# A change to a kernel

A Trainium2 kernel in Tile for eight cores. Each change is traced through the code before it is run; then its result is given, and at the end why.

## The inputs

From the reference program:

~~~python
kernel_name = 'mk_audio_tower_d1_tok_audfeat1024_r4_acee5c'
~~~

The reference program's inputs, by name, type and shape, before any split over the cores:

~~~text
x: bfloat16 [128, 125, 256]
L0_tok_Wv: bfloat16 [256, 256]
L0_tok_bv: bfloat16 [256]
L0_tok_Wo: bfloat16 [256, 256]
L0_tok_bo: bfloat16 [256]
L0_tok_decay_w: bfloat16 [32]
L0_attn_log_dt: bfloat16 [256]
L0_attn_log_A_real: bfloat16 [256, 32]
L0_attn_A_imag: bfloat16 [256, 32]
L0_attn_C: bfloat16 [256, 32, 2]
L0_attn_D: bfloat16 [256]
L0_ffn_rW1: bfloat16 [256, 1024]
L0_ffn_rb1: bfloat16 [1024]
L0_ffn_rW2: bfloat16 [1024, 1024]
L0_ffn_rb2: bfloat16 [1024]
L0_ffn_rW3: bfloat16 [1024, 8]
L0_ffn_rb3: bfloat16 [8]
L0_ffn_eW1: bfloat16 [8, 256, 1024]
L0_ffn_eb1: bfloat16 [8, 1024]
L0_ffn_eW2: bfloat16 [8, 1024, 256]
L0_ffn_eb2: bfloat16 [8, 256]
~~~

## The kernel

This version passes the check below.

~~~python
import math
from contextlib import ExitStack
import numpy as np
import concourse.bass as bass
from concourse import mybir
F32 = mybir.dt.float32
F16 = mybir.dt.float16
BF16 = mybir.dt.bfloat16
ALU = mybir.AluOpType
ACT = mybir.ActivationFunctionType
AX = mybir.AxisListType
T_IN = 125
T = 126
D = 256
NB = 16
E = 8
CAP = 19
H = 1024
GB = 4
NG = NB // GB
GT = GB * T
SL = E * CAP
MAGIC = 12582912.0
TWO_PI = 6.2831850
KSC = 512.0
def input_shard_spec():
    ax = ("core_a", "core_b", "hbm")
    return {
        "x": (ax, None, None),
        "L0_attn_log_dt": (ax,),
        "L0_attn_log_A_real": (ax, None),
        "L0_attn_A_imag": (ax, None),
        "L0_attn_C": (ax, None, None),
        "L0_attn_D": (ax,),
    }
def _consts():
    f = np.arange(T) + 0.5
    ang = 2 * np.pi * np.outer(np.arange(T), f) / (2 * T)
    fc, fs = np.cos(ang), -np.sin(ang)
    c16 = np.zeros((128, 2 * 128 + 4 * T), np.float16)
    c16[:, 0:128] = np.eye(128)
    c16[:T, 128:128 + T] = np.triu(np.ones((T, T)), 1)
    c16[:T, 256:] = np.concatenate([fc, fs, fc.T, fs.T], axis=1)
    cf = np.zeros((128, 32 + T), np.float32)
    cf[:, 0:19] = np.arange(CAP) - 1000.0
    cf[:, 19] = -0.5
    cf[:, 20] = math.pi / 2
    for q in range(4):
        cf[32 * q:32 * q + 32, 24 + q] = 1.0
    cf[:, 32:] = np.arange(T)
    sel = np.kron(np.eye(4), np.ones((1, 32)))
    return c16, cf, sel
def kernel(tc, ins, outs):
    nc = tc.nc
    out = outs[0]
    import ml_dtypes
    bf = ml_dtypes.bfloat16
    c16_np, cf_np, sel_np = _consts()
    c_f16 = nc.inline_tensor(c16_np, name="c_f16")
    c_bf = nc.inline_tensor(np.eye(128).astype(bf), name="c_bf")
    c_f = nc.inline_tensor(cf_np, name="c_f")
    c_s = nc.inline_tensor(sel_np.astype(bf), name="c_s")
    c_z = nc.inline_tensor(np.zeros((256,), bf), name="c_z")
    x = ins["x"]
    g_ = lambda k: ins["L0_" + k]
    V = nc.vector
    mult, add, sub = ALU.mult, ALU.add, ALU.subtract
    with (
        tc.sbuf_pool(name="cst", bufs=1) as cp,
        tc.sbuf_pool(name="wrk", bufs=2) as wp,
        tc.psum_pool(name="ps", bufs=1) as pp,
        tc.tile_pool(name="dr", bufs=1, space=bass.MemoryType.DRAM) as dp,
        ExitStack() as late_stack,
    ):
        ph_stack = ExitStack()
        ph = ph_stack.enter_context(tc.sbuf_pool(name="ph", bufs=1))
        def se_ps(shape, dt=F32, name="se"):
            return pp.tile(shape, dt, name=name, tag="se", bufs=4)
        def mm_ps(shape, dt=F32, name="mm"):
            return pp.tile(shape, dt, name=name, tag="mm", bufs=3)
        def tp_ps(shape, dt, name="tp"):
            return pp.tile(shape, dt, name=name, tag="tp", bufs=1)
        ld = nc.sync.dma_start
        la = ph.tile([128, 8], BF16, name="la")
        ai = ph.tile([128, 8], BF16, name="ai")
        cc_ = ph.tile([128, 8, 2], BF16, name="cc_")
        ldt = ph.tile([4, 8], BF16, name="ldt")
        sel = ph.tile([4, 128], BF16, name="sel")
        cfs = cp.tile([128, 32 + T], F32, name="cfs")
        wbuf = dp.tile([288], BF16, name="wbuf")
        wb = wbuf[:]
        w_in = g_("tok_decay_w")
        flat = lambda k, off, dims: bass.AP(g_(k), off, dims)
        zs = c_z[0:125]
        wo = ph.tile([128, 2, D], BF16, name="wo")
        wv = ph.tile([128, 2, D], BF16, name="wv")
        idb = cp.tile([128, 128], BF16, name="idb")
        wt = cp.tile([T_IN, T], BF16, name="wt")
        wtr = ph.tile([T_IN, T], BF16, name="wtr")
        x_sb = ph.tile([T_IN, NB, D], BF16, name="x_sb")
        c16 = cp.tile([128, 256 + 4 * T], F16, name="c16")
        idh = c16[:, 0:128]
        ustr = c16[:, 128:256]
        dft = [c16[:T, 256 + i * T:256 + (i + 1) * T] for i in range(4)]
        rows = ph.tile([1, 640], BF16, name="rows")
        bvc = ph.tile([128, 2], BF16, name="bvc")
        brow = ph.tile([96, 128], BF16, name="brow")
        nc.scalar.dma_start(ldt[:], flat("attn_log_dt", 0, [[1, 4], [4, 8]]))
        ld(sel[:], c_s[:, :])
        nc.scalar.dma_start(la[:], flat("attn_log_A_real", 0, [[1, 128], [128, 8]]))
        ld(cfs[:], c_f[:, :])
        nc.scalar.dma_start(ai[:], flat("attn_A_imag", 0, [[1, 128], [128, 8]]))
        ld(bass.AP(wb.tensor, wb.offset, [[157, 2], [1, 125]]), bass.AP(zs.tensor, 0, [[125, 2], [1, 125]]))
        ld(wbuf[125:157], w_in[:])
        ld(idb[:], c_bf[:, :])
        ld(wo[:], g_("tok_Wo")[:, :].rearrange("(a p) k -> p a k", p=128))
        ld(wv[:], g_("tok_Wv")[:, :].rearrange("(a p) d -> p a d", p=128))
        ld(x_sb[:, 0:GB], x[0:GB].rearrange("b t d -> t b d"))
        nc.scalar.dma_start(wtr[:], bass.AP(wb.tensor, wb.offset + 32, [[1, T_IN], [1, T]]))
        ld(cc_[:], flat("attn_C", 0, [[2, 128], [256, 8], [1, 2]]))
        ld(c16[:], c_f16[:, :])
        gl = nc.gpsimd.dma_start
        gl(bvc[:], g_("tok_bv")[:].rearrange("(a p) -> p a", p=128))
        gl(rows[:, 0:256], g_("tok_bo")[:].unsqueeze(0))
        gl(rows[:, 512:544], w_in[:].unsqueeze(0))
        gl(rows[:, 256:288], g_("attn_D")[:].unsqueeze(0))
        for g in range(1, NG):
            ld(x_sb[:, g * GB:(g + 1) * GB], x[g * GB:(g + 1) * GB].rearrange("b t d -> t b d"))
        ld(rows[:, 544:552], g_("ffn_rb3")[:].unsqueeze(0))
        ld(brow[0:8], g_("ffn_rb1")[:].rearrange("(m p) -> m p", p=128))
        ld(brow[8:16], g_("ffn_rb2")[:].rearrange("(m p) -> m p", p=128))
        ld(brow[16:80], g_("ffn_eb1")[:, :].rearrange("e (m p) -> (e m) p", p=128))
        ld(brow[80:96], g_("ffn_eb2")[:, :].rearrange("e (m p) -> (e m) p", p=128))
        rw1 = cp.tile([128, 2, H], BF16, name="rw1")
        ld(rw1[:], g_("ffn_rW1")[:, :].rearrange("(k p) h -> p k h", p=128))
        rw2 = cp.tile([128, 8, H], BF16, name="rw2")
        rw3 = cp.tile([128, 8, E], BF16, name="rw3")
        ew1 = cp.tile([128, E, 2, H], BF16, name="ew1")
        ew2 = cp.tile([128, E, 8, D], BF16, name="ew2")
        def load_big():
            V.tensor_copy(rw2[0:1, 0, 0:1], ksl[0:1, 0:1])
            for k in range(8):
                ld(rw2[:, k], g_("ffn_rW2")[k * 128:(k + 1) * 128, :])
            ld(rw3[:], g_("ffn_rW3")[:, :].rearrange("(k p) e -> p k e", p=128))
            for e in range(E):
                ld(ew1[:, e], g_("ffn_eW1")[e].rearrange("(k p) h -> p k h", p=128))
                ld(ew2[:, e], g_("ffn_eW2")[e].rearrange("(k p) d -> p k d", p=128))
        ones = cp.tile([1, 128], F16, name="ones")
        V.memset(ones[:], 1.0)
        G = nc.gpsimd
        dtp = se_ps([128, 8], name="dtp")
        nc.tensor.matmul(dtp[:], lhsT=sel[:], rhs=ldt[:], start=True, stop=True)
        sp = ph.tile([128, 28, 8], F32, name="sp")
        cnt = [0]
        def S():
            cnt[0] += 1
            return sp[:, cnt[0] - 1]
        dt, eA, na, b, th, tau = S(), S(), S(), S(), S(), S()
        nc.scalar.activation(dt, dtp[:], ACT.Exp)
        nc.scalar.activation(eA, la[:], ACT.Exp)
        V.tensor_tensor(na, eA, dt, mult)
        V.scalar_tensor_tensor(th, ai[:], 1.0 / (2 * math.pi), dt, mult, mult)
        BIG = [128, 8, T]
        lg_ = cfs[:, 32:32 + T].unsqueeze(1).to_broadcast(BIG)
        bt = lambda nm, d=F32: ph.tile(BIG, d, name=nm)
        th_b, na_b, rr = bt("th_b"), bt("na_b"), bt("rr")
        fr, ab = th_b, rr
        en, cs, sn = bt("en", F16), bt("cs", F16), bt("sn", F16)
        vr, vi = cs, sn
        G.tensor_tensor(na_b[:], na.unsqueeze(2).to_broadcast(BIG), lg_, mult)
        V.tensor_tensor(th_b[:], th.unsqueeze(2).to_broadcast(BIG), lg_, mult)
        nc.scalar.activation(tau, na, ACT.Tanh, scale=0.5)
        fr1, s1, sb_ = S(), S(), S()
        V.tensor_scalar(fr1, th, MAGIC, MAGIC, add, sub)
        V.tensor_scalar(rr[:], th_b[:], MAGIC, MAGIC, add, sub)
        V.tensor_tensor(fr1, th, fr1, sub)
        V.tensor_tensor(fr[:], th_b[:], rr[:], sub)
        woT = ph.tile([128, 2, D], BF16, name="woT")
        wtp = tp_ps([128, 2, D], BF16)
        for a in range(2):
            for k in range(2):
                nc.tensor.transpose(wtp[:, k, a * 128:(a + 1) * 128], wo[:, a, k * 128:(k + 1) * 128], idb[:])
        nc.scalar.copy(woT[:], wtp[:])
        nc.scalar.activation(en[:], na_b[:], ACT.Exp, scale=-1.0)
        V.scalar_tensor_tensor(ab[:], fr[:], -1.0, fr[:], mult, ALU.max)
        wr0 = wtr[:]
        V.tensor_copy(wt[:], bass.AP(wr0.tensor, wr0.offset + T - 1, [list(wr0.ap[0]), [-1, T]]))
        wcp = mm_ps([128, 2, D], name="wcp")
        for dch in range(2):
            for k in range(2):
                nc.tensor.matmul(
                    wcp[:, dch], lhsT=wv[:, k, dch * 128:(dch + 1) * 128], rhs=woT[:, k],
                    start=(k == 0), stop=(k == 1),
                )
        wct = ph.tile([128, 2, D], F16, name="wct")
        bcp = mm_ps([1, D], name="bcp")
        for k in range(2):
            nc.tensor.matmul(bcp[:], lhsT=bvc[:, k:k + 1], rhs=woT[:, k], start=(k == 0), stop=(k == 1))
        nc.scalar.activation(sn[:], fr[:], ACT.Sin, scale=TWO_PI)
        nc.scalar.activation(s1, fr1, ACT.Sin, scale=TWO_PI / 2)
        nc.scalar.activation(sb_, fr1, ACT.Sin, scale=TWO_PI)
        nc.scalar.activation(cs[:], ab[:], ACT.Sin, scale=-TWO_PI, bias=cfs[:, 20:21])
        nc.scalar.copy(wct[:], wcp[:])
        em, ee, zr, zi, t1, t2, t3, t4, den = S(), S(), S(), S(), S(), S(), S(), S(), S()
        cr, ci, wr_, wi_, CR, CI = S(), S(), S(), S(), S(), S()
        V.tensor_scalar(t1, tau, 1.0, None, add)
        V.reciprocal(t1, t1)
        V.scalar_tensor_tensor(em, tau, -2.0, t1, mult, mult)
        V.tensor_scalar(ee, em, 1.0, None, add)
        V.tensor_tensor(den, eA, eA, mult)
        V.tensor_tensor(t3, ai[:], ai[:], mult)
        V.tensor_tensor(den, den, t3, add)
        V.reciprocal(den, den)
        V.tensor_scalar(den, den, 2.0 * KSC, None, mult)
        V.tensor_tensor(cr, cc_[:, :, 0], den, mult)
        V.tensor_tensor(ci, cc_[:, :, 1], den, mult)
        V.tensor_tensor(t2, s1, s1, mult)
        V.tensor_tensor(t2, t2, ee, mult)
        V.scalar_tensor_tensor(zr, t2, -2.0, em, mult, add)
        V.tensor_tensor(zi, ee, sb_, mult)
        V.tensor_tensor(t1, zi, ai[:], mult)
        V.tensor_tensor(t2, zr, eA, mult)
        V.tensor_tensor(wr_, t1, t2, sub)
        V.tensor_tensor(t3, zi, eA, mult)
        V.tensor_tensor(t4, zr, ai[:], mult)
        V.scalar_tensor_tensor(wi_, t3, -1.0, t4, mult, sub)
        V.tensor_tensor(t1, cr, wr_, mult)
        V.tensor_tensor(t2, ci, wi_, mult)
        V.tensor_tensor(CR, t1, t2, sub)
        V.tensor_tensor(t3, cr, wi_, mult)
        V.tensor_tensor(t4, ci, wr_, mult)
        V.scalar_tensor_tensor(CI, t3, -1.0, t4, mult, sub)
        crb = ph.tile([128, 8, 4], F16, name="crb")
        cib = ph.tile([128, 8, 4], F16, name="cib")
        mq = cfs[:, 24:28].unsqueeze(1).to_broadcast([128, 8, 4])
        V.tensor_tensor(crb[:], CR.unsqueeze(2).to_broadcast([128, 8, 4]), mq, mult)
        V.tensor_tensor(cib[:], CI.unsqueeze(2).to_broadcast([128, 8, 4]), mq, mult)
        sw = ph.tile([1, 1], F32, name="sw")
        V.tensor_reduce(sw[:], rows[:, 512:544], AX.X, add)
        bc = ph.tile([1, D], F16, name="bc")
        V.scalar_tensor_tensor(bc[:], bcp[:], sw[:], rows[:, 0:256], mult, add)
        V.tensor_tensor(vi[:], en[:], sn[:], mult)
        V.tensor_tensor(vr[:], en[:], cs[:], mult)
        ksl = ph.tile([T, 64], F16, name="ksl")
        ksa = ph.tile([T, 8, 64], F16, name="ksa")
        ks = ph.tile([T, 2, D], F16, name="ks")
        def k_spectrum():
            ktp = mm_ps([T, 32], name="ktp")
            for hh in range(8):
                o = ktp[:, 4 * hh:4 * hh + 4]
                nc.tensor.matmul(o, lhsT=vr[:, hh], rhs=crb[:, hh], start=True, stop=False)
                nc.tensor.matmul(o, lhsT=vi[:, hh], rhs=cib[:, hh], start=False, stop=True)
            kts = ph.tile([T, 32], F16, name="kts")
            V.tensor_scalar(kts[:], ktp[:], 1.0 / KSC, None, mult)
            V.scalar_tensor_tensor(kts[0:1], ktp[0:1], 1.0 / KSC, rows[:, 256:288], mult, add)
            khp = mm_ps([T, 2, 32], name="khp")
            for c in range(2):
                nc.tensor.matmul(khp[:, c], lhsT=dft[c], rhs=kts[:], start=True, stop=True)
            V.tensor_scalar(ksl[:], khp[:].rearrange("p c h -> p (c h)"), 1.0 / T, None, mult)
            with tc.collective(replica_groups=[list(range(8))], shared_outs=[ksa[:]], sems=1) as cc:
                cc.remote_dma_broadcast_einops(ksa[:], ksl[:], remote_sem=cc.sems[0], repeat="R p f -> S p R f")
                cc.wait_inc(cc.sems[0], 16, acquire=[ksa[:]])
        def ks_merge():
            V.tensor_copy(ks[:].rearrange("p c (r h) -> p c r h", r=8), ksa[:].rearrange("p r (c h) -> p c r h", c=2))
        bia = cp.tile([128, 96], F32, name="bia")
        nb1 = cp.tile([128, E, 8], F32, name="nb1")
        b1h = cp.tile([128, E, 8], F16, name="b1h")
        rb3 = cp.tile([1, GB, E], F16, name="rb3")
        def biases():
            btp = tp_ps([128, 96], BF16)
            nc.tensor.transpose(btp[:], brow[:], idb[:96, :96])
            nc.scalar.copy(bia[:], btp[:])
            G.tensor_scalar(nb1[:].rearrange("p e m -> p (e m)"), bia[:, 16:80], -1.0, None, mult)
            G.tensor_copy(b1h[:].rearrange("p e m -> p (e m)"), bia[:, 16:80])
            G.tensor_copy(rb3[:], rows[:, 544:552].unsqueeze(1).to_broadcast([1, GB, E]))
        h_sb = cp.tile([T, NB, D], F32, name="h_sb")
        usa = ph.tile([T, 8, 2, 2, D], F16, name="usa")
        ev = [0]
        def evac_relu(dst, src, bias):
            ev[0] += 1
            if ev[0] % 2:
                nc.scalar.activation(dst, src, ACT.Relu, bias=bias)
            else:
                nc.vector.tensor_scalar(dst, src, bias, 0.0, ALU.add, ALU.max)
        def evac_copy(dst, src):
            ev[0] += 1
            if ev[0] % 2:
                nc.scalar.copy(dst, src)
            else:
                nc.vector.tensor_copy(dst, src)
        def ln(src, norm_src, dst, nm):
            st = wp.tile([T, 2, 6], F32, name="st" + nm)
            mv = wp.tile([T, 2, 2], F32, name="mv" + nm)
            rs = wp.tile([T, 2], F32, name="rs" + nm)
            for i in range(2):
                V.bn_stats(st[:, i], src[:, i])
                V.bn_aggr(mv[:, i], st[:, i])
            G.tensor_scalar(rs[:], mv[:, :, 1], 1e-5, None, add)
            G.tensor_tensor(rs[:], rs[:], cfs[:T, 19:20].to_broadcast([T, 2]), ALU.pow)
            for i in range(2):
                V.tensor_scalar(dst[:, i], norm_src[:, i], mv[:, i, 0:1], rs[:, i:i + 1], sub, mult)
        ztok = {}
        zTs = {}
        lt = None
        def a1(c):
            sT = wp.tile([128, 2, 2, T], F16, name="sT")
            sps = se_ps([128, 2, 2, T], name="sps")
            for k in range(2):
                for i in range(2):
                    nc.tensor.matmul(sps[:, k, i], lhsT=x_sb[:, 2 * c + i, k * 128:(k + 1) * 128], rhs=wt[:], start=True, stop=True)
            nc.scalar.copy(sT[:], sps[:])
            return sT
        def a2(c, sT):
            hp = se_ps([T, 2, D], name="hp")
            for i in range(2):
                nc.tensor.matmul(hp[:, i], lhsT=ones[:, :T], rhs=bc[:], start=True, stop=False)
                for k in range(2):
                    nc.tensor.matmul(hp[:, i], lhsT=sT[:, k, i], rhs=wct[:, k], start=False, stop=(k == 1))
            hs = h_sb[:, 2 * c:2 * c + 2]
            nc.scalar.copy(hs, hp[:])
            u = wp.tile([T, 2, D], F16, name="u")
            ln(hp, hs, u, "a")
            return u
        def a3(c, u):
            for q in range(2):
                up = mm_ps([T, 2, D], name="up")
                nc.tensor.matmul(up[:], lhsT=dft[q], rhs=u[:], start=True, stop=True)
                if q:
                    V.tensor_copy(usa[:, c, q], up[:])
                else:
                    nc.scalar.copy(usa[:, c, q], up[:])
        def b1(c):
            us_ = usa[:, c].rearrange("p a b d -> p (a b) d")
            pa = ph.tile([T, 2, 2, D], F16, name="pa", bufs=2)
            pb = ph.tile([T, 2, 2, D], F16, name="pb", bufs=2)
            V.tensor_tensor(pa[:].rearrange("p a b d -> p (a b) d"), us_, ks[:, 0].unsqueeze(1).to_broadcast([T, 4, D]), mult)
            V.tensor_tensor(pb[:].rearrange("p a b d -> p (a b) d"), us_, ks[:, 1].unsqueeze(1).to_broadcast([T, 4, D]), mult)
            yr = ph.tile([T, 2, D], F16, name="yr", bufs=2)
            yi = ph.tile([T, 2, D], F16, name="yi", bufs=2)
            G.tensor_tensor(yi[:], pa[:, 1], pb[:, 0], add)
            V.tensor_tensor(yr[:], pa[:, 0], pb[:, 1], sub)
            return yr, yi
        def b2(c, y):
            g = c // 2
            if c % 2 == 0:
                ztok[g] = wp.tile([T, GB, D], F16, name="zt", bufs=4)
                zTs[g] = wp.tile([128, 2, GT], F16, name="zT", bufs=3)
            yp = se_ps([T, 2, D], name="yp")
            nc.tensor.matmul(yp[:], lhsT=dft[2], rhs=y[0][:], start=True, stop=False)
            nc.tensor.matmul(yp[:], lhsT=dft[3], rhs=y[1][:], start=False, stop=True)
            hs = h_sb[:, 2 * c:2 * c + 2]
            V.tensor_tensor(hs, yp[:], hs, add)
            o = 2 * (c % 2)
            ln(hs, hs, ztok[g][:, o:o + 2], "b")
        def b3(c):
            g = c // 2
            zt, zT = ztok[g], zTs[g]
            o = 2 * (c % 2)
            tp = tp_ps([128, 2, 2, T], F16)
            for k in range(2):
                for i in range(2):
                    nc.tensor.transpose(tp[:, k, i], zt[:, o + i, k * 128:(k + 1) * 128], idh[:T, :T])
            nc.scalar.copy(zT[:, :, o * T:(o + 2) * T], tp[:].rearrange("p k b t -> p k (b t)"))
        def gen_b(cs_):
            ys = {}
            n = len(cs_)
            for j in range(n + 2):
                if 0 <= j - 2 < n:
                    b3(cs_[j - 2])
                    yield
                if j < n:
                    ys[j] = b1(cs_[j])
                    yield
                if 0 <= j - 1 < n:
                    b2(cs_[j - 1], ys[j - 1])
                    yield
        h2s = {}
        def gen_r(g):
            zT = zTs[g]
            h1 = wp.tile([128, 8, GT], F16, name="h1", bufs=1)
            for m in range(8):
                ps = mm_ps([128, GT], name="l1")
                for k in range(2):
                    nc.tensor.matmul(ps[:], lhsT=rw1[:, k, m * 128:(m + 1) * 128], rhs=zT[:, k], start=(k == 0), stop=(k == 1))
                evac_relu(h1[:, m], ps[:], bia[:, m:m + 1])
                yield
            h2 = wp.tile([128, 8, GT], F16, name="h2", bufs=1)
            h2s[g] = h2
            for m in range(8):
                ps = mm_ps([128, GT], name="l2")
                for k in range(8):
                    nc.tensor.matmul(ps[:], lhsT=rw2[:, k, m * 128:(m + 1) * 128], rhs=h1[:, k], start=(k == 0), stop=(k == 7))
                    if k in (1, 3, 5):
                        yield
                if g < 2:
                    nc.scalar.activation(h2[:, m], ps[:], ACT.Relu, bias=bia[:, 8 + m:9 + m])
                else:
                    evac_relu(h2[:, m], ps[:], bia[:, 8 + m:9 + m])
                yield
        rt = {}
        def gen_post(g):
            h2 = h2s[g]
            lp = tp_ps([T, GB, E], F32, name="lp")
            nc.tensor.matmul(lp[:], lhsT=ones[:, :T], rhs=rb3[:], start=True, stop=False, skip_group_check=True)
            for i in range(GB):
                for k in range(8):
                    nc.tensor.matmul(lp[:, i], lhsT=h2[:, k, i * T:(i + 1) * T], rhs=rw3[:, k], start=False, stop=(k == 7), skip_group_check=True)
            lg = wp.tile([T, GB, E], F32, name="lg")
            V.tensor_copy(lg[:], lp[:])
            m8 = wp.tile([T, GB, 8], F32, name="m8")
            for i in range(GB):
                V.max(m8[:, i], lg[:, i])
            mask = wp.tile([T, GB, E], F16, name="mask")
            V.tensor_tensor(mask[:], lg[:], m8[:, :, 1:2].to_broadcast([T, GB, E]), ALU.is_ge)
            V.tensor_tensor(lg[:], lg[:], m8[:, :, 0:1].to_broadcast([T, GB, E]), ALU.subtract)
            ex = wp.tile([T, GB, E], F32, name="ex")
            nc.scalar.activation(ex[:], lg[:], ACT.Exp)
            yield
            pp_ = tp_ps([T, GB, E], F32, name="pos")
            nc.tensor.matmul(pp_[:], lhsT=ustr[:T, :T], rhs=mask[:], start=True, stop=True)
            sm = wp.tile([T, GB], F32, name="smx")
            V.tensor_reduce(sm[:], ex[:], AX.X, ALU.add)
            V.reciprocal(sm[:], sm[:])
            gate = wp.tile([T, GB, E], F16, name="gate")
            V.tensor_tensor(gate[:], ex[:], sm[:].unsqueeze(2).to_broadcast([T, GB, E]), ALU.mult)
            pm = wp.tile([T, GB, E], F32, name="pm")
            V.scalar_tensor_tensor(pm[:], mask[:], -1000.0, pp_[:], ALU.mult, ALU.add)
            P = wp.tile([T, GB, E, CAP], F16, name="P")
            Gt = wp.tile([T, GB, E, CAP], F16, name="G")
            pmb = pm[:].rearrange("p b e -> p (b e)").unsqueeze(2).to_broadcast([T, GB * E, CAP])
            gtb = gate[:].rearrange("p b e -> p (b e)").unsqueeze(2).to_broadcast([T, GB * E, CAP])
            V.tensor_tensor(P[:].rearrange("p b e s -> p (b e) s"), pmb, cfs[:T, 0:19].unsqueeze(1).to_broadcast([T, GB * E, CAP]), ALU.is_equal)
            G.tensor_tensor(Gt[:].rearrange("p b e s -> p (b e) s"), P[:].rearrange("p b e s -> p (b e) s"), gtb, ALU.mult)
            rt[g] = (P, Gt)
            yield
        xds, gts, eos = {}, {}, {}
        def gen_head(g):
            P, Gt = rt[g]
            xd = xds[g] = lt.tile([128, 2, E, GB, CAP], F16, name="xd")
            zt = ztok[g]
            for c in range(2):
                for k in range(2):
                    dpp = se_ps([128, 2, E, CAP], name="dpp")
                    for i in range(2):
                        b = 2 * c + i
                        nc.tensor.matmul(dpp[:, i], lhsT=zt[:, b, k * 128:(k + 1) * 128], rhs=P[:, b].rearrange("p e s -> p (e s)"), start=True, stop=True)
                    evac_copy(xd[:, k, :, 2 * c:2 * c + 2, :], dpp[:].rearrange("p b e s -> p e b s"))
                    yield
            GTt = gts[g] = lt.tile([76, GB, 2, T], F16, name="GT")
            gp = tp_ps([76, GB, 2, T], F16)
            for i in range(GB):
                for hf in range(2):
                    nc.tensor.transpose(gp[:, i, hf], Gt[:, i, 4 * hf:4 * hf + 4].rearrange("p e s -> p (e s)"), idh[:T, :T])
            evac_copy(GTt[:], gp[:])
            yield
        NSL = GB * CAP
        def gen_e(g):
            xd = xds[g]
            eo = eos[g] = lt.tile([128, 2, GB, E, CAP], F16, name="eo")
            hids = {}
            def l1(e, mh):
                if mh == 0:
                    hids[e] = lt.tile([128, 8, NSL], F16, name="hid", bufs=3)
                hid = hids[e]
                hps = mm_ps([128, 4, NSL], name="hps")
                for m4 in range(4):
                    m = mh * 4 + m4
                    for k in range(2):
                        nc.tensor.matmul(hps[:, m4], lhsT=ew1[:, e, k, m * 128:(m + 1) * 128], rhs=xd[:, k, e].rearrange("p b s -> p (b s)"), start=(k == 0), stop=(k == 1))
                if mh == 0:
                    V.tensor_tensor(hid[:, 0:4], hps[:], nb1[:, e, 0:4].unsqueeze(2).to_broadcast([128, 4, NSL]), ALU.max)
                else:
                    for m4 in range(4):
                        m = 4 + m4
                        nc.scalar.activation(hid[:, m], hps[:, m4], ACT.Relu, bias=bia[:, 16 + e * 8 + m:17 + e * 8 + m])
            def l2(e, dch):
                hid = hids[e]
                eps_ = se_ps([128, GB, CAP], name="eps")
                for k in range(8):
                    nc.tensor.matmul(eps_[:].rearrange("p b s -> p (b s)"), lhsT=ew2[:, e, k, dch * 128:(dch + 1) * 128], rhs=hid[:, k], start=(k == 0), stop=(k == 7))
                V.tensor_scalar(eo[:, dch, :, e], eps_[:], ec[:, e, dch:dch + 1], None, ALU.add)
            l1(0, 0)
            yield
            l1(0, 1)
            yield
            for e in range(E):
                for q in range(2):
                    if e + 1 < E:
                        l1(e + 1, q)
                        yield
                for q in range(2):
                    l2(e, q)
                    yield
        def gen_tail(g):
            eo, GTt = eos[g], gts[g]
            for c in range(2):
                et = tp_ps([76, 2, 2, 2, 128], F16)
                es = lt.tile([76, 2, 2, 2, 128], F16, name="es")
                for i in range(2):
                    for hf in range(2):
                        for dch in range(2):
                            nc.tensor.transpose(et[:, i, hf, dch], eo[:, dch, 2 * c + i, 4 * hf:4 * hf + 4].rearrange("p e s -> p (e s)"), idh[:])
                nc.scalar.copy(es[:, 0], et[:, 0])
                V.tensor_copy(es[:, 1], et[:, 1])
                yield
                op = se_ps([T, 2, D], name="op")
                for i in range(2):
                    for hf in range(2):
                        nc.tensor.matmul(op[:, i], lhsT=GTt[:, 2 * c + i, hf], rhs=es[:, i, hf].rearrange("p a d -> p (a d)"), start=(hf == 0), stop=(hf == 1))
                b0 = g * GB + 2 * c
                og = lt.tile([T, 2, D], BF16, name="og")
                V.tensor_tensor(og[:], op[:], h_sb[:, b0:b0 + 2], add)
                every = lt.tile([T, 8, 2 * D], BF16, name="every")
                with tc.collective(replica_groups=[list(range(8))], shared_outs=[every[:]], sems=1) as cc:
                    cc.remote_dma_broadcast_einops(
                        every[:], og[:].rearrange("p b d -> p (b d)"), remote_sem=cc.sems[0], repeat="R p f -> S p R f"
                    )
                    cc.wait_inc(cc.sems[0], 16, acquire=[every[:]])
                for r in range(8):
                    nc.sync.dma_start(
                        out[r * NB + b0:r * NB + b0 + 2].rearrange("b t d -> t b d"),
                        every[:, r].rearrange("p (b d) -> p b d", b=2),
                    )
                yield
        ec = cp.tile([128, E, 2], F32, name="ec")
        def gen_init_e():
            ecp = se_ps([128, E, 2], name="ecp")
            for e in range(E):
                for dch in range(2):
                    for k in range(4):
                        nc.tensor.matmul(ecp[:, e, dch:dch + 1], lhsT=ew2[:, e, k, dch * 128:(dch + 1) * 128], rhs=b1h[:, e, k:k + 1], start=(k == 0), stop=(k == 3))
            V.tensor_tensor(ec[:].rearrange("p e d -> p (e d)"), ecp[:].rearrange("p e d -> p (e d)"), bia[:, 80:96], add)
            yield
        def gen_swap():
            nonlocal lt
            ph_stack.close()
            lt = late_stack.enter_context(tc.sbuf_pool(name="late", bufs=2, reuse_waits="tile"))
            yield
        def seq(*fs):
            for f in fs:
                yield from f()
        def weave(main, bg, every, first=0):
            for n, _ in enumerate(main):
                if bg is not None and n >= first and (n - first) % every == 0:
                    next(bg, None)
        def drain(bg):
            for _ in bg:
                pass
        sT_, u_ = {}, {}
        for j in range(8 + 3):
            if j < 8:
                sT_[j] = a1(j)
            if j == 1:
                k_spectrum()
                load_big()
            if 0 <= j - 3 < 8:
                a3(j - 3, u_.pop(j - 3))
            if 0 <= j - 1 < 8:
                u_[j - 1] = a2(j - 1, sT_.pop(j - 1))
            if j == 6:
                biases()
            if j == 8:
                ks_merge()
        bb = gen_b(list(range(8)))
        for _ in range(3 * 2 + 1):
            next(bb)
        weave(gen_r(0), bb, 4, 2)
        b_rest = bb
        bb = seq(lambda: b_rest, lambda: gen_post(0), gen_init_e, gen_swap, lambda: gen_head(0))
        weave(gen_r(1), bb, 2)
        drain(bb)
        bb = gen_post(1)
        weave(gen_e(0), bb, 8, 2)
        drain(bb)
        bb = seq(lambda: gen_tail(0), lambda: gen_head(1))
        weave(gen_r(2), bb, 4, 2)
        drain(bb)
        bb = gen_post(2)
        weave(gen_e(1), bb, 8, 2)
        drain(bb)
        bb = seq(lambda: gen_tail(1), lambda: gen_head(2))
        weave(gen_r(3), bb, 4, 2)
        drain(bb)
        bb = seq(lambda: gen_post(3), lambda: gen_head(3))
        weave(gen_e(2), bb, 4, 2)
        drain(bb)
        bb = gen_tail(2)
        weave(gen_e(3), bb, 4, 2)
        drain(bb)
        drain(gen_tail(3))
~~~

## The check

Each version is built for the chip and then run in the instruction-level simulator with its race detector on. The run must end, and the outputs must be finite and agree with the reference within bounds. A version can fail by a data race, a semaphore race, a deadlock, NaN or inf, wrong values, a read of memory that it has not written, or a refusal by the build. The simulator fills memory that was never written with NaN and refuses most reads of bytes that still belong to an earlier tile. Tile gives a tile its slot at its first write; tiles of one tag take their slots in the order in which the code first writes them, while other ready work may be reordered; a deadlock over slots is found when the kernel is built.

## Change 1, to the kernel above

~~~diff
--- before.py
+++ after.py
@@ -546,45 +546,47 @@
         def drain(bg):
             for _ in bg:
                 pass
-        sT_, u_ = {}, {}
-        for j in range(8 + 3):
-            if j < 8:
-                sT_[j] = a1(j)
-            if j == 1:
-                k_spectrum()
-                load_big()
-            if 0 <= j - 3 < 8:
-                a3(j - 3, u_.pop(j - 3))
-            if 0 <= j - 1 < 8:
-                u_[j - 1] = a2(j - 1, sT_.pop(j - 1))
-            if j == 6:
-                biases()
-            if j == 8:
-                ks_merge()
-        bb = gen_b(list(range(8)))
-        for _ in range(3 * 2 + 1):
-            next(bb)
-        weave(gen_r(0), bb, 4, 2)
-        b_rest = bb
-        bb = seq(lambda: b_rest, lambda: gen_post(0), gen_init_e, gen_swap, lambda: gen_head(0))
-        weave(gen_r(1), bb, 2)
-        drain(bb)
-        bb = gen_post(1)
-        weave(gen_e(0), bb, 8, 2)
-        drain(bb)
-        bb = seq(lambda: gen_tail(0), lambda: gen_head(1))
-        weave(gen_r(2), bb, 4, 2)
-        drain(bb)
-        bb = gen_post(2)
-        weave(gen_e(1), bb, 8, 2)
-        drain(bb)
-        bb = seq(lambda: gen_tail(1), lambda: gen_head(2))
-        weave(gen_r(3), bb, 4, 2)
-        drain(bb)
-        bb = seq(lambda: gen_post(3), lambda: gen_head(3))
-        weave(gen_e(2), bb, 4, 2)
-        drain(bb)
-        bb = gen_tail(2)
-        weave(gen_e(3), bb, 4, 2)
-        drain(bb)
-        drain(gen_tail(3))
+        ET = mybir.EngineType
+        with tc.manual_schedule(engines={ET.PE}):
+            sT_, u_ = {}, {}
+            for j in range(8 + 3):
+                if j < 8:
+                    sT_[j] = a1(j)
+                if j == 1:
+                    k_spectrum()
+                    load_big()
+                if 0 <= j - 3 < 8:
+                    a3(j - 3, u_.pop(j - 3))
+                if 0 <= j - 1 < 8:
+                    u_[j - 1] = a2(j - 1, sT_.pop(j - 1))
+                if j == 6:
+                    biases()
+                if j == 8:
+                    ks_merge()
+            bb = gen_b(list(range(8)))
+            for _ in range(3 * 2 + 1):
+                next(bb)
+            weave(gen_r(0), bb, 4, 2)
+            b_rest = bb
+            bb = seq(lambda: b_rest, lambda: gen_post(0), gen_init_e, gen_swap, lambda: gen_head(0))
+            weave(gen_r(1), bb, 2)
+            drain(bb)
+            bb = gen_post(1)
+            weave(gen_e(0), bb, 8, 2)
+            drain(bb)
+            bb = seq(lambda: gen_tail(0), lambda: gen_head(1))
+            weave(gen_r(2), bb, 4, 2)
+            drain(bb)
+            bb = gen_post(2)
+            weave(gen_e(1), bb, 8, 2)
+            drain(bb)
+            bb = seq(lambda: gen_tail(1), lambda: gen_head(2))
+            weave(gen_r(3), bb, 4, 2)
+            drain(bb)
+            bb = seq(lambda: gen_post(3), lambda: gen_head(3))
+            weave(gen_e(2), bb, 4, 2)
+            drain(bb)
+            bb = gen_tail(2)
+            weave(gen_e(3), bb, 4, 2)
+            drain(bb)
+            drain(gen_tail(3))
~~~

### Trace

1. The diff has one hunk.
   - It adds `ET = mybir.EngineType`.
   - It adds `with tc.manual_schedule(engines={ET.PE}):` and indents the whole driver beneath it, from `sT_, u_ = {}, {}` to `drain(gen_tail(3))`.
   - No tile, tag, `bufs`, shape, index, semaphore or operand changes.
   - It touches the order of TensorE instructions. Indirectly it touches slots whose release or first write waits on TensorE, among them PSUM tags `se` (4), `mm` (3), `tp` (1), and SBUF tags `sT`, `u`, `zT`, `h1`, `h2`, `hid`, `xd`, `GT`, `eo`, `es`.

2. What the call does is not printed. By its name and argument, TensorE keeps the order of the code and the other engines stay scheduled as before. The question is then whether any TensorE instruction in code order waits on something that only a later TensorE instruction can release. The setup matmuls (`dtp`, `wtp`, `wcp`, `bcp`) precede the block and depend on nothing inside it.

3. First loop, tag `sT` with 2 slots. At j=0 `a1(0)` runs. At j=1 come `a1(1)`, `k_spectrum`, then `a2(0)`, which reads sT(0). At j=2 `a1(2)` needs the slot of sT(0), whose last reader `a2(0)` is earlier. At j=7, sT(7) needs sT(5), read by `a2(5)` at j=6. This closes.

4. Tag `u` with 2 slots. At j=3, `a3(j - 3, ...)` stands before `a2(j - 1, ...)`: u(0) is read, then u(2) is written into its slot. The last trips only read. This closes on that statement order.

5. `k_spectrum` under fixed order: `mm` holds wcp, bcp, ktp, and khp is the fourth tile, so it needs one of them released. wcp's reader is `nc.scalar.copy(wct[:], wcp[:])`, on ScalarE and dependent on nothing later. The matmuls need vr, vi, crb and cib from earlier vector work. TensorE stalls there, but no later matmul feeds those values.

6. Tag `se`: the order is dtp, sps(0), sps(1), hp(0), sps(2), hp(1) and so on. sps(2) takes dtp's slot, already read by the `ACT.Exp` line. hp tiles are read by `nc.scalar.copy(hs, hp[:])` and `bn_stats`, neither waiting for a later matmul. `biases()` takes `tp` after wtp, which was copied to woT. This closes.

7. Phase b counts. `gen_b` yields 1 + 2 + 6·3 + 2 + 1 = 24 times. Seven are taken first, and the seventh is b3(1), so zT(0) is complete before `gen_r(0)`. `gen_r` yields 8 + 8·4 = 40 times; `weave(gen_r(0), bb, 4, 2)` steps at n = 2, 6, ..., 38, ten steps, so 17 are consumed and 7 remain. b3(3) is yield 13, so zT(1) exists before `gen_r(1)`. zT(3) is first written at b3(6) and takes zT(0)'s slot, whose readers in `gen_r(0)` are past.

8. The tight place is `h2`, `bufs=1`. In `weave(gen_r(1), bb, 2)` background step s runs at n = 2(s−1). Steps 1–7 are b_rest, and step 8, at n = 14, is the first part of `gen_post(0)`, which reads h2(0). In `gen_r(1)`, l1 uses n = 0..7; l2 with m=0 yields at n = 8, 9, 10; then `nc.scalar.activation(h2[:, m], ...)` runs, and n = 11 follows. So the first write of h2(1) stands in the code before the last reads of h2(0). Does TensorE block before reaching those reads?

9. TensorE order from there: l2 m=0 complete, m=1 with k=0,1 (n=12), k=2,3 (n=13), k=4,5 (n=14), then the `lp` matmuls. The unreleased `mm` tiles are ps(m=0) and ps(m=1), two of three slots. The l1 tiles drain into h1(1), whose slot was freed by the completed `gen_r(0)` matmuls. So TensorE reaches `lp` without needing the held evacuation. The first matmul that needs ps(m=0) released is m=3, which comes after `lp`. Had step 8 fallen past m=2, the fixed order would have closed a cycle; it falls inside m=1.

10. `lp` needs the single `tp` slot, last used by b3(7) at step 7, n = 12. Its reader is `nc.scalar.copy(zT[...])` on ScalarE, written after the held h2(1) activation at n = 11. If ScalarE were also fixed, the cycle would be: activation waits for lp, lp waits for the copy, the copy sits behind the activation. The argument is `{ET.PE}` only, so the copy is other ready work and may go first. The same pair exists without the change, and ready work passing the held activation resolves it. `lp` also needs `rb3` and `rw3`, supplied by earlier G and DMA work. Then h2(0) is released and the activations proceed.

11. The later steps of this weave: step 9 `pos` needs `tp`, released by `V.tensor_copy(lg[:], lp[:])`. Step 10 `gen_init_e` makes TensorE wait for all of ew2, loaded by DMAs dependent only on ksl; this is a stall only. Step 11 closes `ph`, and steps 12–16 are `gen_head(0)`. Every `ph` reader (b1, b2, biases and ks_merge among them) is earlier in code, so the first write of xd waits on no later matmul. Twenty steps are available, enough for these 16.

12. Accumulation groups. `gen_r` leaves a ps group open across yields. The background there uses only `se` and `tp`, and two live PSUM tiles do not share a bank, so no other `start=True` clears its written-bits. The Trainium skill's PSUM page states that a first matmul clears the bits of the whole bank; `lp` has one `start=True` first and every other matmul with `start=False`, and code order keeps that sequence. hps, ecp and sps run each group to its end before the next.

13. Remaining phases. `hid` with 3 slots: l1(e+1) precedes l2(e), so two are live. `gen_post(1)` is drained before `gen_r(2)` rewrites h2, and likewise `gen_post(2)` before `gen_r(3)`. xd(2) takes xd(0)'s slot after `gen_e(0)`; xd(3) takes xd(1)'s after `gen_e(1)`. eo(2) and GT(2) follow `gen_tail(0)`; eo(3) and GT(3) follow `gen_tail(1)`. P(2) comes after `gen_head(0)`. In each tail, et, es and op run straight through. No later matmul is needed anywhere.

14. Values and races. The dependencies between engines are still tracked from the same accesses. The TensorE page says matmuls start and complete in program order, which code order does not disturb. The collectives keep their order and their waits. No space changes.

15. Scope: `lt`, `late_stack` and the lambdas lie outside or bind as before. `late` is opened inside the new context and closed by `late_stack` after it; the printed lines show no objection, and the handling of the call is not printed.

16. Weighed: the riskiest access is the h2(1) activation against the h2(0) reads at n = 14. It is closed by `bufs=3` on `mm` and by ScalarE staying free to reorder. No certain fault was found; the remaining risk is a slot deadlock through the builder's treatment of the fixed order. The forecast is a pass.

Verdict before the run: it passes the check (chance of passing: 79 in 100).

### Result

The version passed the check.

## Why change 1 passed

A near version deadlocked:

~~~text
concourse.bass_interp.DeadlockException: Deadlock detected!
Tile h2_938 (needed by I-969, InstActivation from kernel.py::396) is waiting for a slot of tag 'h2' (without tag= or offset=, a tile's tag is its name) of pool 'wrk' (bufs=1); all of that tag's slots are held by h2_704.
Tile lp_983 (needed by I-984, InstMatmult from kernel.py::404) is waiting for a slot of tag 'tp' of pool 'ps' (bufs=1); all of that tag's slots are held by tp_973.
If the tiles on a line above must be live at the same time, raise bufs= for their tag or give some of them another tag.
[cut]
~~~

From that version to this one:

~~~diff
--- before.py
+++ after.py
@@ -548,5 +548,5 @@
                 pass
         ET = mybir.EngineType
-        with tc.manual_schedule(engines={ET.PE, ET.Activation, ET.DVE, ET.Pool}):
+        with tc.manual_schedule(engines={ET.PE}):
             sT_, u_ = {}, {}
             for j in range(8 + 3):
~~~

The place most easily broken is the single-slot tag `h2`. `weave(gen_r(1), bb, 2)` starts `gen_post(0)` at n = 14, after `gen_r(1)` has already written `nc.scalar.activation(h2[:, m], ps[:], ACT.Relu, ...)` for m = 0. That write needs the slot of the earlier `h2`, which the `lp` matmuls, later in the code, still read.

In the near version, Activation, DVE and Pool were held to code order too. The message shows the activation waiting for `h2_704`'s slot and the `lp` matmul waiting for the `tp` slot held by `tp_973`. That `tp` tile is b3(7)'s, the tile of its tag first written just before `lp`, and its release needs `nc.scalar.copy(zT[:, :, o * T:(o + 2) * T], ...)`, which stands behind the blocked activation on ScalarE. That closes the cycle.

With `engines={ET.PE}` the copy may pass the activation; `tp` is released, `lp` runs, and the old `h2` is freed. TensorE in code order reaches `lp` with only two l2 tiles unreleased, of the three `mm` slots. The deciding rule is that a held engine cannot pass an instruction waiting for a slot. The message and the code support it.

On a chip. No chip run of this version is shown, and a pass in the simulator leaves that open.

The trace in hindsight. The forecast was right. Steps 8 to 10 decided it: step 10 described the cycle that appears once ScalarE is fixed. Some clauses are false, without effect on the outcome. Step 11 calls the ew2 loads dependent on ksl, but `V.tensor_copy(rw2[0:1, 0, 0:1], ksl[0:1, 0:1])` writes only into rw2, so no data ties the ew2 loads to ksl. Step 13 says that et, es and op run straight through, but a `yield` in `gen_tail` stands between the copies into es and the op matmuls, so matmuls of the woven phase can come between them; et's readers are written before that `yield`, so the single `tp` slot still waits on no later matmul. The result settles step 2's doubt, that TensorE's order alone closes no cycle, and step 15's, that closing `late_stack` after the block is accepted. The reading of `manual_schedule` in step 2 rested on a name, since its code is not printed; the near version's message agrees with it.

To carry over. When an engine is pinned to code order, check each single-slot tag whose new tile is written in the code before the old tile's last reader: no release that reader needs may stand behind that write on a pinned engine.
